# A change to a kernel

A Trainium2 kernel in raw Bass. Each change is traced through the code before it is run; then its result is given, and at the end why.

## The inputs

From the reference program:

~~~python
kernel_name = 'mk_macaron_d1_jaxref_r8_b28879'
_drawn_inputs = setup_inputs
def setup_inputs(seed: int=0):
    np.random.seed(seed)
    _w = jnp.asarray
    def _L0_attn_setup():
        import jax, jax.numpy as jnp
        import numpy as np
        D_MODEL = 256
        D_HEAD = 128
        N_HEADS = 16
        D_LATENT = 64
        B = 2
        S = 256
        key = jax.random.key(seed)
        ks = jax.random.split(key, 6)
        sc = 0.02
        return {'x': jax.random.normal(ks[0], (B, S, D_MODEL), jnp.float32), 'W_down': jax.random.normal(ks[1], (D_LATENT, D_MODEL), jnp.float32) * sc, 'W_uk': jax.random.normal(ks[2], (N_HEADS * D_HEAD, D_LATENT), jnp.float32) * sc, 'W_uv': jax.random.normal(ks[3], (N_HEADS * D_HEAD, D_LATENT), jnp.float32) * sc, 'W_q': jax.random.normal(ks[4], (N_HEADS * D_HEAD, D_MODEL), jnp.float32) * sc, 'W_o': jax.random.normal(ks[5], (D_MODEL, N_HEADS * D_HEAD), jnp.float32) * sc}
    _L0_attn_in = _L0_attn_setup()
    def _L0_ffn_setup():
        import jax, jax.numpy as jnp
        import numpy as np
        import math
        NUM_EXPERTS = 12
        TOP_K = 2
        CAP_FACTOR = 1.25
        key = jax.random.key(seed)
        k0, k1, k2, k3, k4 = jax.random.split(key, 5)
        B, S, H, F = (4, 512, 256, 32)
        hidden_states = jax.random.normal(k0, (B, S, H), jnp.float32)
        gate_w = jax.random.normal(k1, (NUM_EXPERTS, H), jnp.float32) * 0.02
        w1 = jax.random.normal(k2, (NUM_EXPERTS, F, H), jnp.float32) * 0.02
        w2 = jax.random.normal(k3, (NUM_EXPERTS, H, F), jnp.float32) * 0.02
        w3 = jax.random.normal(k4, (NUM_EXPERTS, F, H), jnp.float32) * 0.02
        return dict(hidden_states=hidden_states, gate_w=gate_w, w1=w1, w2=w2, w3=w3)
    _L0_ffn_in = _L0_ffn_setup()
    _d = {'L0_attn_x': _L0_attn_in['x'], 'L0_attn_W_down': _L0_attn_in['W_down'], 'L0_attn_W_uk': _L0_attn_in['W_uk'], 'L0_attn_W_uv': _L0_attn_in['W_uv'], 'L0_attn_W_q': _L0_attn_in['W_q'], 'L0_attn_W_o': _L0_attn_in['W_o'], 'L0_ffn_gate_w': _L0_ffn_in['gate_w'], 'L0_ffn_w1': _L0_ffn_in['w1'], 'L0_ffn_w2': _L0_ffn_in['w2'], 'L0_ffn_w3': _L0_ffn_in['w3']}
    _x0 = _d['L0_attn_x']
    _d['L0_attn_x'] = jax.random.normal(jax.random.fold_in(jax.random.key(seed), 1), (2, 512, 256), dtype=_x0.dtype)
    del _x0
    return _d
def setup_inputs(seed=0):
    import zlib
    import numpy as np
    out = dict(_drawn_inputs(seed))
    spreads = {}
    factors = {'L0_attn_W_down': 7.206,
     'L0_attn_W_uk': 8.0,
     'L0_attn_W_uv': 6.324,
     'L0_attn_W_q': 8.0,
     'L0_attn_W_o': 6.436,
     'L0_ffn_gate_w': 8.0,
     'L0_ffn_w1': 8.0,
     'L0_ffn_w2': 8.0,
     'L0_ffn_w3': 8.0}
    for name, (base, spread) in spreads.items():
        noise = np.random.default_rng([zlib.crc32(name.encode()), seed]).standard_normal(out[name].shape)
        drawn = base * np.exp(spread * noise) if base else spread * noise
        out[name] = jnp.asarray(drawn.astype(out[name].dtype))
    for name, factor in factors.items():
        out[name] = (out[name] * factor).astype(out[name].dtype)
    return out
~~~

## The kernel

This version passes the check below. Parts that the changes do not touch are left out, as marked.

~~~python
import concourse.bass as bass
from concourse import mybir
from contextlib import ExitStack
def bass_macaron_moe_mla_moe(
    nc: bass.Bass,
    x_in: bass.AP,
    W_down: bass.AP,
    W_uk: bass.AP,
    W_uv: bass.AP,
    W_q: bass.AP,
    W_o: bass.AP,
    gate_w: bass.AP,
    w1: bass.AP,
    w2: bass.AP,
    w3: bass.AP,
    out: bass.AP,
):
    F32 = mybir.dt.float32
    BF16 = mybir.dt.bfloat16
    FP16 = mybir.dt.float16
    I32 = mybir.dt.int32
    ALU = mybir.AluOpType
    ACT = mybir.ActivationFunctionType
    AX = mybir.AxisListType
    P = 128
    B, SEQ, D = x_in.shape
    T = B * SEQ
    NB = T // P
    SB = SEQ // P
    DC = D // P
    HALF = T // 2
    HB = HALF // P
    E, F, _ = w1.shape
    EF = E * F
    FC = EF // P
    EPC = P // F
    CAP = -(-T * 5 // (E * 4))
    LAT = W_down.shape[0]
    H = W_uk.shape[0] // P
    NP = H // 2
    SCALE = 1.0 / float(P) ** 0.5
    EPS = 1e-5
    HUGE = 1.5e38
    HEAD_UNITS = [[(0, 2, 0), (0, 0, 3 * P)], [(0, 3, 0)], [(0, 1, 0), (1, 1, 2 * P)],
                  [(1, 2, 0), (1, 0, 3 * P)], [(1, 3, 0)]]
    HU = len(HEAD_UNITS)
    UNITS = 2 * HU
    LAST_UNIT = [2, 4]
    SCORE_BANK = [0, 1, 7, 2, 0, 1, 2, 0, 1, 7]
    HELD_BY = [-3, -2, -1, -4, 0, 1, 3, 4, 5, None]
    OUT_BANK = [2, 0, 1, 7, 3, 2, 5, 4]
    x_d = x_in.rearrange("b s d -> (b s) d").rearrange("(n p) d -> p n d", p=P)
    out_d = out.rearrange("b s d -> (b s) d").rearrange("(n p) d -> p n d", p=P)
    ctx = ExitStack()
    with ctx:
        def sb(name, shape, dt):
            return ctx.enter_context(nc.sbuf_tensor(name, shape, dt))
        def sem(name):
            return ctx.enter_context(nc.semaphore(name))
        ident = sb("ident", [P, P], F32)
# ... lines 61 to 67 left out
        X = sb("X", [P, NB, D], F32)
# ... lines 69 to 121 left out
        uc = wqo[:, :, :].rearrange("p a n -> p (a n)").bitcast(BF16).rearrange("p (h t) -> p h t", h=H)
        woT_buf = sb("woT_buf", [P, 2, H * D], BF16)
        woT = [woT_buf[:, part, :].rearrange("p (h d) -> p h d", h=H) for part in range(2)]
        c_hi = woT_buf[:, :, :].rearrange("p a n -> p (a n)").rearrange("p (i n c) -> p i n c", i=NP, n=NB)
        wuv_hl = [sb("wuv_hi", [P, H, LAT], BF16), sb("wuv_lo", [P, H, LAT], BF16)]
        c_lo = ffn_buf[:, :, :].rearrange("p a n -> p (a n)").bitcast(BF16).rearrange("p (i n c) -> p i n c", i=NP, n=NB)
# ... lines 128 to 130 left out
        latT_lo = sb("latT_lo", [P, T], BF16)
        lat = sb("lat", [P, NB, 2 * LAT + 1], BF16)
        stage = sb("stage", [P, 2, T], BF16)
        prob = sb("prob", [P, 2, SEQ], F32)
        pT_hi = sb("pT_hi", [P, 2, SEQ], FP16)
        pT_lo = sb("pT_lo", [P, 2, SEQ], FP16)
        nmax = sb("nmax", [P, UNITS, 2], F32)
        rsum = sb("rsum", [P, B, SB], F32)
        craw = sb("craw", [P, B, SB, LAT], F32)
        cst = sb("cst", [P, B, SB, LAT], F32)
        bank = [ctx.enter_context(nc.psum_tensor(f"bank{i}", [P, 512], F32)) for i in range(8)]
# ... lines 142 to 186 left out
        n_lo = sem("n_lo")
# ... lines 188 to 190 left out
        u_ps = sem("u_ps")
        u_hi = sem("u_hi")
        u_lo = sem("u_lo")
        u_moved = [sem(f"u_moved{t}") for t in range(2)]
        s_ps = sem("s_ps")
        max_ready = sem("max_ready")
        prob_ready = sem("prob_ready")
        pT_ps = sem("pT_ps")
        pThi_ready = sem("pThi_ready")
        pTlo_ready = sem("pTlo_ready")
        ctx_ps = sem("ctx_ps")
        rsum_ready = sem("rsum_ready")
        ctx_free = sem("ctx_free")
        cst_ready = sem("cst_ready")
        chi_ready = sem("chi_ready")
        clo_ready = sem("clo_ready")
        chi_last = sem("chi_last")
        clo_last = sem("clo_last")
        cT_early = sem("cT_early")
        cT_mid = sem("cT_mid")
# ... lines 211 to 223 left out
        N_W = 2 * DC + 3
        GATE_AT = D + DC * LAT
        def tokens(t):
            return slice(t * HALF, (t + 1) * HALF)
        def blk(n):
            return slice(n * P, (n + 1) * P)
        def beyond(i, j):
            return isinstance(i, int) and i * UNITS + j >= NP * UNITS
        @block.sync
        def _(sp):
            sp.dma_start(X[:, 0:HB // 2, :], x_d[:, 0:HB // 2, :]).then_inc(ld["x0"], 16)
            sp.dma_start(w3n[:, :, :], w3.rearrange("e f d -> (e f) d").rearrange("(j p) d -> p j d", p=P)).then_inc(ld["w3"], 16)
            sp.dma_start(gaten[:, :], gate_w).then_inc(ld["gate"], 16)
            for c in range(DC):
                sp.dma_start(w2n[:, c, :].rearrange("p (e f) -> p e f", e=E),
                             w2[:, blk(c), :].rearrange("e p f -> p e f")).then_inc(ld["w2"], 16)
            sp.dma_start(wdn[:, :], W_down).then_inc(ld["wd"], 16)
            sp.dma_start(wq, W_q.rearrange("(h p) d -> p h d", p=P)).then_inc(ld["wq"], 16)
            sp.dma_start(wuk[:, :, :], W_uk.rearrange("(h p) l -> p h l", p=P)).then_inc(ld["wuk"], 16)
            sp.dma_start(wo, W_o.rearrange("(c p) n -> p c n", p=P)).then_inc(ld["wo"], 16)
            sp.dma_start(wuv[:, :, :], W_uv.rearrange("(h p) l -> p h l", p=P)).then_inc(ld["wuv"], 16)
            sp.wait_ge(woT_hi, 8)
            def transpose_context(i, first, until, done):
                for part, c in enumerate((c_hi, c_lo)):
                    sp.dma_start_transpose(cT[:, i, part, first:until, :],
                                           c[:, i, first:until, :].rearrange("p n c -> p (n c)")).then_inc(done, 16)
            for i in range(NP):
                for t in range(2):
                    sp.wait_ge(u_lo, i * 2 + (t + 1))
                    for side in range(2):
                        for part in range(2):
                            sp.dma_start(uc[LAT * part:LAT * (part + 1), i * 2 + side:i * 2 + side + 1, tokens(t)],
                                         stage[LAT * side:LAT * (side + 1), part:part + 1, tokens(t)]).then_inc(u_moved[t], 16)
                if i >= 2:
                    sp.wait_ge(clo_ready, B + 2 * B * (i - 1))
                    transpose_context(i - 2, 0, NB, cT_early)
            sp.wait_ge(clo_ready, B + 2 * B * (NP - 1))
            transpose_context(NP - 2, 0, NB, cT_mid)
            for b in range(B):
                sp.wait_ge(clo_ready, B + 2 * B * (NP - 1) + b + 1)
                sp.wait_ge(clo_last, b + 1)
                transpose_context(NP - 1, SB * b, SB * (b + 1), cT_last[b])
            for n in range(NB):
                sp.wait_ge(x_added[2], n + 1)
                sp.dma_start(out_d[:, n, :], X[:, n, :]).then_inc(stored, 16)
            sp.wait_ge(stored, 16 * NB)
        @block.gpsimd
        def _(pool):
            nc.gpsimd.memset(onesb[:, :], 1.0).then_inc(ones_ready, 1)
            nc.gpsimd.memset(ident[:, :], 0.0)
            nc.gpsimd.memset(tri[:, :], 1.0)
# ... lines 275 to 296 left out
            def ffn(L):
                for c in range(DC):
                    pool.wait_ge(xT_32[L], c + 1)
                    nc.gpsimd.tensor_tensor(xT_lo[:, c, tokens(0)], xT[:, c, :], xT_hi[:, c, tokens(0)],
                                            ALU.subtract).then_inc(xTlo_ready[2 * L], 1)
                if L == 0:
                    pool.wait_ge(w_lo, N_W + 1)
                    nc.gpsimd.tensor_copy(gate_parts[:, :, 0, :], gateT[:, :, :]).then_inc(gate_step, 1)
                    pool.wait_ge(gate_step, 1)
                    nc.gpsimd.tensor_tensor(gate_rest[:, :, :], gateT[:, :, :], gate_parts[:, :, 0, :], ALU.subtract).then_inc(gate_step, 1)
                    pool.wait_ge(gate_step, 2)
                    nc.gpsimd.tensor_copy(gate_parts[:, :, 1, :], gate_rest[:, :, :]).then_inc(gate_step, 1)
                    pool.wait_ge(gate_step, 3)
                    nc.gpsimd.tensor_tensor(gate_parts[:, :, 2, :], gate_rest[:, :, :], gate_parts[:, :, 1, :], ALU.subtract).then_inc(gate_step, 1)
                for s in (0, 1, 3):
                    t, j = divmod(s, FC)
                    pool.wait_ge(hThi_ready[L], s + 1)
                    nc.gpsimd.tensor_tensor(hT_lo[:, j, tokens(t)], g[:, j, tokens(t)], hT_hi[:, j, tokens(t)],
                                            ALU.subtract).then_inc(hTlo_pool[L], 1)
            ffn(0)
            pool.wait_ge(ld["wuv"], 16)
            nc.gpsimd.tensor_copy(wuv_hl[0][:, :, :], wuv[:, :, :]).then_inc(wuv_hi, 1)
            pool.wait_ge(wuv_hi, 1)
            nc.gpsimd.tensor_tensor(wuv_hl[1][:, :, :], wuv[:, :, :], wuv_hl[0][:, :, :], ALU.subtract).then_inc(wuv_lo, 1)
            pool.wait_ge(n_hi, 4)
            def divide_context(i, side):
                for b in range(B):
                    of_head = slice(LAT * side, LAT * (side + 1))
                    pool.wait_ge(rsum_ready, i * (2 * B) + (side * B + b + 1))
                    pool.wait_ge(ctx_free, i * (2 * B) + (side * B + B + b + 1))
                    nc.gpsimd.tensor_tensor(cst[:, b, :, :], craw[:, b, :, :],
                                            rsum[:, b, :].unsqueeze(2).to_broadcast([P, SB, LAT]), ALU.mult).then_inc(cst_ready, 1)
                    pool.wait_ge(cst_ready, i * (2 * B) + (side * B + b + 1))
                    hi, lo = (c[:, bass.ds(i, 1), SB * b:SB * (b + 1), of_head].rearrange("p i n l -> p (i n) l") for c in (c_hi, c_lo))
                    nc.gpsimd.tensor_copy(hi, cst[:, b, :, :]).then_inc(chi_ready, 1)
                    pool.wait_ge(chi_ready, i * (2 * B) + (side * B + b + 1))
                    nc.gpsimd.tensor_tensor(lo, cst[:, b, :, :], hi, ALU.subtract).then_inc(clo_ready, 1)
            with pool.Fori(0, NP - 1) as i:
                for side in range(2):
                    divide_context(i, side)
            divide_context(NP - 1, 0)
            ffn(1)
        @block.scalar
        def _(act):
            act.dma_start(X[:, HB // 2:HB, :], x_d[:, HB // 2:HB, :]).then_inc(ld["x0"], 16)
            act.dma_start(w1n[:, :, :], w1.rearrange("e f d -> (e f) d").rearrange("(j p) d -> p j d", p=P)).then_inc(ld["w1"], 16)
            act.dma_start(X[:, HB:NB, :], x_d[:, HB:NB, :]).then_inc(ld["x1"], 16)
            def layernorm_std(i, t):
                act.wait_ge(var_ready[i], t + 1)
                half = slice(t * HB, (t + 1) * HB)
                nc.scalar.activation(std[:, half], ve[:, half], ACT.Sqrt).then_inc(std_ready[i], 1)
# ... lines 348 to 354 left out
            def ffn(L):
                def copy_h1(s):
                    act.wait_ge(h_ps[L], s + 1)
                    if s >= 2:
                        act.wait_ge(z_ready[L], s - 1)
                    nc.scalar.copy(h1c[:, s % 2, :], bank[2 * (s % 2)][:, :]).then_inc(h1_ready[L], 1)
                def silu(s):
                    t, j = divmod(s, FC)
                    act.wait_ge(z_ready[L], s + 1)
                    nc.scalar.activation(g[:, j, tokens(t)], g[:, j, tokens(t)], ACT.Silu).then_inc(silu_ready[L], 1)
                def split_h(s):
                    t, j = divmod(s, FC)
                    act.wait_ge(hw_ready[L], s + 1)
                    nc.scalar.copy(hT_hi[:, j, tokens(t)], g[:, j, tokens(t)]).then_inc(hThi_ready[L], 1)
                copy_h1(0)
                split_xT(L, 1)
                copy_h1(1)
                silu(0)
                silu(1)
                act.wait_ge(dlt_ready[L], 1)
                nc.scalar.activation(share[:, 0, :], dlt[:, :], ACT.Tanh, scale=-0.5)
                nc.scalar.activation(share[:, 1, :], dlt[:, :], ACT.Tanh, scale=0.5).then_inc(share_ready[L], 1)
                copy_h1(2)
                copy_h1(3)
                silu(2)
                silu(3)
                split_h(0)
                split_h(1)
                copy_h1(4)
                silu(4)
                split_h(2)
                copy_h1(5)
                silu(5)
                for s in range(3, 2 * FC):
                    split_h(s)
# ... lines 390 to 405 left out
            for k in range(2 * DC):
                t, c = divmod(k, DC)
                act.wait_ge(xT_ps[1], k + 1)
                nc.scalar.copy(xT_hi[:, c, tokens(t)], bank[k][:, :]).then_inc(xThi_ready[1], 1)
            def split_woT(k):
                act.wait_ge(woT_ps, k + 1)
                nc.scalar.copy(woT[0][:, 2 * k:2 * k + 2, :].rearrange("p h d -> p (h d)"), bank[4 + k % 3][:, :]).then_inc(woT_hi, 1)
            def split_N(k):
                act.wait_ge(n_ps, k + 1)
                nc.scalar.copy(Nv[0][:, 2 * k:2 * k + 2, :].rearrange("p h d -> p (h d)"), bank[3 + k][:, :]).then_inc(n_hi, 1)
            def split_queries(i, t):
                if not isinstance(i, int):
                    act.wait_ge(u_moved[t], i * 64)
                act.wait_ge(u_ps, i * 2 + (t + 1))
                nc.scalar.copy(stage[:, 0, tokens(t)], bank[7][:, :]).then_inc(u_hi, 1)
            def exponent(i, j):
                u = j % UNITS
                act.wait_ge(max_ready, i * UNITS + (j + 1))
                for n, (b, q, at) in enumerate(HEAD_UNITS[u % HU]):
                    cols = slice(at, at + P * (q + 1))
                    last = nc.scalar.activation(prob[:, u % 2, cols], bank[SCORE_BANK[u]][:, cols], ACT.Exp,
                                                bias=nmax[:, u, n:n + 1])
                last.then_inc(prob_ready, 1)
            def split(i, j):
                act.wait_ge(pT_ps, i * UNITS + (j + 1))
                nc.scalar.copy(pT_hi[:, j % 2, :], bank[3 + j % 2][:, :]).then_inc(pThi_ready, 1)
            def attention_step(i, j, queries=True):
                if not beyond(i, j + 3):
                    exponent(i, j + 3)
                if queries and j in (1, 3):
                    split_queries(i + 1, j // 2)
                if not beyond(i, j + 2):
                    split(i, j + 2)
            for k in range(3):
                split_woT(k)
# ... lines 441 to 443 left out
            for t in range(2):
                act.wait_ge(lat_ps, t + 1)
                nc.scalar.copy(latT_hi[:, tokens(t)], bank[t][:, :]).then_inc(lat_hi, 1)
            split_queries(0, 1)
            act.wait_ge(lat_ps, 3)
            nc.scalar.copy(lat[:, :, 0:LAT], bank[2][:, :].rearrange("p (n l) -> p n l", n=NB)).then_inc(lat_hi, 1)
            for k in range(4):
                split_N(k)
            exponent(0, 0)
            exponent(0, 1)
            split(0, 0)
            exponent(0, 2)
            split(0, 1)
            attention_step(0, 0)
            with act.Fori(0, NP - 1) as i:
                for j in range(1, UNITS + 1):
                    attention_step(i, j)
            for j in range(1, UNITS - 2):
                attention_step(NP - 1, j, queries=False)
            def split_last_context(b):
                act.wait_ge(ctx_free, (H - 1) * B + B + b + 1)
                nc.scalar.copy(c_hi[:, NP - 1, SB * b:SB * (b + 1), LAT:2 * LAT], cst[:, b, :, :]).then_inc(chi_last, 1)
            split_last_context(0)
            split_last_context(1)
# ... lines 468 to 472 left out
        def _(dve):
# ... lines 474 to 512 left out
            def over_experts(v):
                return v.unsqueeze(2).to_broadcast([P, NB, E])
# ... lines 515 to 613 left out
            def split_woT(k):
                dve.wait_ge(woT_hi, k + 1)
                hi, lo = (w[:, 2 * k:2 * k + 2, :].rearrange("p h d -> p (h d)") for w in woT)
                nc.vector.tensor_tensor(lo, bank[4 + k % 3][:, :], hi, ALU.subtract).then_inc(woT_lo, 1)
            def split_N(k):
                dve.wait_ge(n_hi, k + 1)
                hi, lo = (m[:, 2 * k:2 * k + 2, :].rearrange("p h d -> p (h d)") for m in Nv)
                nc.vector.tensor_tensor(lo, bank[3 + k][:, :], hi, ALU.subtract).then_inc(n_lo, 1)
            def split_queries(i, t):
                dve.wait_ge(u_hi, i * 2 + (t + 1))
                nc.vector.tensor_tensor(stage[:, 1, tokens(t)], bank[7][:, :], stage[:, 0, tokens(t)],
                                        ALU.subtract).then_inc(u_lo, 1)
            def row_max(i, j):
                u = j % UNITS
                dve.wait_ge(s_ps, i * UNITS + (j + 1))
                parts = HEAD_UNITS[u % HU]
                src = bank[SCORE_BANK[u]]
                if len({q for _, q, _ in parts}) == 1:
                    last = nc.vector.tensor_reduce(nmax[:, u, 0:len(parts)], src[:, :].rearrange("p (a n) -> p a n", a=len(parts)),
                                                   AX.X, ALU.max, negate=True)
                else:
                    for n, (b, q, at) in enumerate(parts):
                        last = nc.vector.tensor_reduce(nmax[:, u, n:n + 1], src[:, at:at + P * (q + 1)], AX.X, ALU.max, negate=True)
                last.then_inc(max_ready, 1)
            def split(i, j):
                dve.wait_ge(pThi_ready, i * UNITS + (j + 1))
                nc.vector.tensor_tensor(pT_lo[:, j % 2, :], bank[3 + j % 2][:, :], pT_hi[:, j % 2, :],
                                        ALU.subtract).then_inc(pTlo_ready, 1)
            def take_context(i, side, b):
                src = bank[5 + b][:, 0:SB * (LAT + 1)].rearrange("p (q l) -> p q l", q=SB)
                dve.wait_ge(clo_ready, i * (2 * B) + (side * B + 1 + b))
                dve.wait_ge(ctx_ps, i * (2 * B) + (side * B + b + 1))
                nc.vector.reciprocal(rsum[:, b, :], src[:, :, LAT]).then_inc(rsum_ready, 1)
                nc.vector.tensor_copy(craw[:, b, :, :], src[:, :, 0:LAT]).then_inc(ctx_free, 1)
            def normalise_last(b):
                src = bank[5 + b][:, 0:SB * (LAT + 1)].rearrange("p (q l) -> p q l", q=SB)
                dve.wait_ge(clo_ready, (H - 1) * B + 1 + b)
                dve.wait_ge(ctx_ps, (H - 1) * B + b + 1)
                nc.vector.reciprocal(rsum[:, b, :], src[:, :, LAT]).then_inc(rsum_ready, 1)
                dve.wait_ge(rsum_ready, (H - 1) * B + b + 1)
                nc.vector.tensor_tensor(cst[:, b, :, :], src[:, :, 0:LAT],
                                        rsum[:, b, :].unsqueeze(2).to_broadcast([P, SB, LAT]), ALU.mult).then_inc(ctx_free, 1)
            def attention_step(i, j, queries=True):
                side, unit = divmod(j - 1, HU)
                if j and unit in LAST_UNIT:
                    take_context(i, side, LAST_UNIT.index(unit))
                if not beyond(i, j + 1):
                    split(i, j + 1)
                if not beyond(i, j + 4):
                    row_max(i, j + 4)
                if queries and j in (1, 3):
                    split_queries(i + 1, j // 2)
            for k in range(3):
                split_woT(k)
            split_queries(0, 0)
            for k in range(3, 8):
                split_woT(k)
            for t in range(2):
                dve.wait_ge(lat_hi, t + 1)
                nc.vector.tensor_tensor(latT_lo[:, tokens(t)], bank[t][:, :], latT_hi[:, tokens(t)],
                                        ALU.subtract).then_inc(lat_lo, 1)
            split_queries(0, 1)
            dve.wait_ge(lat_hi, 3)
            nc.vector.tensor_tensor(lat[:, :, LAT + 1:2 * LAT + 1], bank[2][:, :].rearrange("p (n l) -> p n l", n=NB),
                                    lat[:, :, 0:LAT], ALU.subtract).then_inc(lat_lo, 1)
            nc.vector.memset(rsum[:, :, :], 0.0).then_inc(ctx_free, B)
            nc.vector.memset(cst[:, :, :, :], 0.0).then_inc(clo_ready, B)
            for k in range(4):
                split_N(k)
            for j in range(4):
                row_max(0, j)
            split(0, 0)
            attention_step(0, 0)
            with dve.Fori(0, NP - 1) as i:
                for j in range(1, UNITS + 1):
                    attention_step(i, j)
            for j in range(1, UNITS - 2):
                attention_step(NP - 1, j, queries=False)
            def split_last_context(b):
                dve.wait_ge(chi_last, b + 1)
                hi, lo = (c[:, NP - 1, SB * b:SB * (b + 1), LAT:2 * LAT] for c in (c_hi, c_lo))
                nc.vector.tensor_tensor(lo, cst[:, b, :, :], hi, ALU.subtract).then_inc(clo_last, 1)
            def add_attention(n):
                dve.wait_ge(attn_ps, n + 1)
                nc.vector.tensor_tensor(X[:, n, :], X[:, n, :], bank[OUT_BANK[n]][:, 0:D], ALU.add).then_inc(x_added[1], 1)
# ... lines 699 to 715 left out
        def _(pe):
            mm = nc.tensor.matmul
            def split_product(dst, left, right, K, start=True, stop=True):
                terms = [(0, 0, k) for k in range(K)] + [(0, 1, k) for k in range(K)] + [(1, 0, k) for k in range(K)]
                for n, (a, b, k) in enumerate(terms):
                    last = mm(dst, left(k)[a], right(k)[b], start=start and n == 0, stop=stop and n == len(terms) - 1)
                return last
# ... lines 723 to 728 left out
            def ffn(L):
                HIDDEN = [(0, n, w, k) for n in range(2) for w in range(2) for k in range(DC)]
                HI = len(HIDDEN)
# ... lines 732 to 773 left out
                FIRST, SECOND = (slice(k * NB * E, (k + 1) * NB * E) for k in range(2))
# ... lines 775 to 790 left out
                def positions():
                    rank_within(1, False, True).then_inc(pos_ps[L], 1)
# ... lines 793 to 876 left out
            def transpose_W_o(k):
                if k < 3:
                    pe.wait_ge(m_lo, k + 1)
                else:
                    pe.wait_ge(woT_lo, k - 2)
                for h in range(2):
                    for c in range(DC):
                        at = D * h + P * c
                        last = nc.tensor.transpose(bank[4 + k % 3][:, at:at + P], wo[:, c, blk(2 * k + h)], ident[:, :])
                last.then_inc(woT_ps, 1)
            def queries(i, t):
                if not (isinstance(i, int) and t == 0):
                    pe.wait_ge(u_lo, i * 2 + t)
                split_product(bank[7][:, :],
                              lambda k: [m[:, k, bass.ds(i * 2, 2), :].rearrange("p h l -> p (h l)") for m in Mq],
                              lambda k: [xT_hi[:, k, tokens(t)], xT_lo[:, k, tokens(t)]], DC).then_inc(u_ps, 1)
            def scores(i, j):
                u = j % UNITS
                first_use = {0: 0, 2: 1}
                if u in first_use:
                    pe.wait_ge(u_moved[first_use[u]], i * 64 + 64 * (j // UNITS + 1))
                if HELD_BY[u] is None:
                    if not (isinstance(i, int) and i == NP - 1):
                        pe.wait_ge(u_lo, i * 2 + 4)
                else:
                    held = HELD_BY[u] + j - u
                    if not (isinstance(i, int) and i * UNITS + held < 0):
                        pe.wait_ge(prob_ready, i * UNITS + (held + 1))
                dst = bank[SCORE_BANK[u]]
                for n, (b, q, at) in enumerate(HEAD_UNITS[u % HU]):
                    cols = slice(at, at + P * (q + 1))
                    keys = slice(SEQ * b, SEQ * b + P * (q + 1))
                    queries_of = uc[:, i * 2 + j // HU, SEQ * b + P * q:SEQ * b + P * (q + 1)]
                    mm(dst[:, cols], queries_of, latT_hi[:, keys], start=True, stop=False)
                    mm(dst[:, cols], queries_of, latT_lo[:, keys], start=False, stop=False)
                    last = mm(dst[:, cols][:, P * q:], identb[:, :], maskneg[:, :], start=False, stop=True)
                last.then_inc(s_ps, 1)
            def transposes(i, j):
                pe.wait_ge(prob_ready, i * UNITS + (j + 1))
                if not (isinstance(i, int) and i == 0 and j < 2):
                    pe.wait_ge(pTlo_ready, i * UNITS + (j - 1))
                for k in range(SB):
                    last = nc.tensor.transpose(bank[3 + j % 2][:, blk(k)], prob[:, j % 2, blk(k)], ident[:, :])
                last.then_inc(pT_ps, 1)
            def context(i, j):
                unit = j % HU
                if unit == 0 or unit == 2:
                    pe.wait_ge(ctx_free, i * (2 * B) + (j // HU * B + unit // 2 + 1))
                pe.wait_ge(pTlo_ready, i * UNITS + (j + 1))
                for b, q, at in HEAD_UNITS[unit]:
                    dst = bank[5 + b][:, q * (LAT + 1):(q + 1) * (LAT + 1)]
                    for k in range(q + 1):
                        n = SB * b + k
                        p_hi, p_lo = (p[:, j % 2, at + P * k:at + P * (k + 1)] for p in (pT_hi, pT_lo))
                        mm(dst, p_hi, lat[:, n, 0:LAT + 1], start=(k == 0), stop=False)
                        mm(dst[:, 0:LAT], p_hi, lat[:, n, LAT + 1:2 * LAT + 1], start=False, stop=False)
                        last = mm(dst, p_lo, lat[:, n, 0:LAT + 1], start=False, stop=(k == q))
                if unit in LAST_UNIT:
                    last.then_inc(ctx_ps, 1)
            def attention_step(i, j, with_queries=True):
                if with_queries and j in (1, 3):
                    queries(i + 1, j // 2)
                if not beyond(i, j + 4):
                    scores(i, j + 4)
                context(i, j)
                if not beyond(i, j + 2):
                    transposes(i, j + 2)
            for k in range(3):
                transpose_W_o(k)
# ... lines 946 to 967 left out
                                         lambda _: [w[:, 4 * k + h, :] for w in wuv_hl],
                                         lambda _: [w[:, 4 * k + h, :] for w in woT], 1)
                last.then_inc(n_ps, 1)
            pe.wait_ge(lat_lo, 3)
            for j in range(3):
                scores(0, j)
            pe.wait_ge(n_lo, 4)
            transposes(0, 0)
            scores(0, 3)
            transposes(0, 1)
            attention_step(0, 0)
            with pe.Fori(0, NP - 1) as i:
                for j in range(1, UNITS + 1):
                    attention_step(i, j)
            TERMS = [(0, 0), (0, 1), (1, 0)]
            def project(n, first, until):
                for i in range(first, until):
                    for part, w in TERMS:
                        last = mm(bank[OUT_BANK[n]][:, 0:D], cT[:, i, part, n, :], Nv[w][:, i, :],
                                  start=(i == 0 and (part, w) == TERMS[0]), stop=(i == NP - 1 and (part, w) == TERMS[-1]))
                if until == NP:
                    last.then_inc(attn_ps, 1)
            for j in range(1, UNITS):
                attention_step(NP - 1, j, with_queries=False)
            pe.wait_ge(cT_early, 16 * 2 * (NP - 2))
            for n in range(HB):
                project(n, 0, NP - 2)
            pe.wait_ge(cT_mid, 16 * 2)
            pe.wait_ge(cT_last[0], 16 * 2)
            for n in range(HB):
# ... lines 998 to 1007 left out
_INS = ['L0_attn_x', 'L0_attn_W_down', 'L0_attn_W_uk', 'L0_attn_W_uv', 'L0_attn_W_q', 'L0_attn_W_o',
        'L0_ffn_gate_w', 'L0_ffn_w1', 'L0_ffn_w2', 'L0_ffn_w3']
_OUTS = [((2, 512, 256), 'float32')]
def kernel(**inputs):
# ... lines 1012 to 1017 left out
    for name in _INS:
        a = _np.ascontiguousarray(inputs[name])
        arrays[f"in_{name}_dram"] = a
        args.append(nc.dram_tensor(f"in_{name}_dram", a.shape, _mybir.dt.from_np(a.dtype), kind="ExternalInput").ap())
    for i, (shape, dtype) in enumerate(_OUTS):
        dt = _mybir.dt.from_np(_np.dtype(dtype))
        args.append(nc.dram_tensor(f"out_{i}_dram", shape, dt, kind="ExternalOutput").ap())
# ... lines 1025 to 1029 left out
~~~

## The check

Each version is built for the chip and then run in the instruction-level simulator with its race detector on. The run must end, and the outputs must be finite and agree with the reference within bounds. A version can fail by a data race, a semaphore race, a deadlock, NaN or inf, wrong values, a read of memory that it has not written, or a refusal by the build. The simulator fills memory that was never written with NaN and refuses most reads of bytes that still belong to an earlier tile.

## Change 1, to the kernel above

~~~diff
--- before.py
+++ after.py
@@ -46,8 +46,13 @@
     HU = len(HEAD_UNITS)
     UNITS = 2 * HU
     LAST_UNIT = [2, 4]
-    SCORE_BANK = [0, 1, 7, 2, 0, 1, 2, 0, 1, 7]
-    HELD_BY = [-3, -2, -1, -4, 0, 1, 3, 4, 5, None]
+    SCORE_BANK = [0, 1, 7, 2, 0, 1, 2, 0, 1, 2]
+    HELD_BY = [-3, -2, None, -1, 0, 1, 3, 4, 5, 6]
+    LEAD = 7
+    BY_DMA = [1, 3, 6, 8]
+    BY_PE = [u for u in range(UNITS) if u not in BY_DMA]
+    ND, NPE = len(BY_DMA), len(BY_PE)
+    PROBS = 5
     OUT_BANK = [2, 0, 1, 7, 3, 2, 5, 4]
     x_d = x_in.rearrange("b s d -> (b s) d").rearrange("(n p) d -> p n d", p=P)
     out_d = out.rearrange("b s d -> (b s) d").rearrange("(n p) d -> p n d", p=P)
@@ -131,7 +136,9 @@
         latT_lo = sb("latT_lo", [P, T], BF16)
         lat = sb("lat", [P, NB, 2 * LAT + 1], BF16)
         stage = sb("stage", [P, 2, T], BF16)
-        prob = sb("prob", [P, 2, SEQ], F32)
+        prob = sb("prob", [P, PROBS, SEQ], F32)
+        prob_hl = sb("prob_hl", [P, 2, 2, SEQ], FP16)
+        turned = sb("turned", [P, 2, 2, SEQ], FP16)
         pT_hi = sb("pT_hi", [P, 2, SEQ], FP16)
         pT_lo = sb("pT_lo", [P, 2, SEQ], FP16)
         nmax = sb("nmax", [P, UNITS, 2], F32)
@@ -195,6 +202,10 @@
         s_ps = sem("s_ps")
         max_ready = sem("max_ready")
         prob_ready = sem("prob_ready")
+        prob_hi = sem("prob_hi")
+        prob_lo = sem("prob_lo")
+        prob_turned = [sem(f"prob_turned{r}") for r in range(2)]
+        turned_used = sem("turned_used")
         pT_ps = sem("pT_ps")
         pThi_ready = sem("pThi_ready")
         pTlo_ready = sem("pTlo_ready")
@@ -227,6 +238,9 @@
             return slice(t * HALF, (t + 1) * HALF)
         def blk(n):
             return slice(n * P, (n + 1) * P)
+        def in_order(units, i, j):
+            assert j % UNITS in units
+            return i * len(units) + (j // UNITS * len(units) + units.index(j % UNITS))
         def beyond(i, j):
             return isinstance(i, int) and i * UNITS + j >= NP * UNITS
         @block.sync
@@ -247,18 +261,38 @@
                 for part, c in enumerate((c_hi, c_lo)):
                     sp.dma_start_transpose(cT[:, i, part, first:until, :],
                                            c[:, i, first:until, :].rearrange("p n c -> p (n c)")).then_inc(done, 16)
+            def move_queries(i, t):
+                sp.wait_ge(u_lo, i * 2 + (t + 1))
+                for side in range(2):
+                    for part in range(2):
+                        sp.dma_start(uc[LAT * part:LAT * (part + 1), i * 2 + side:i * 2 + side + 1, tokens(t)],
+                                     stage[LAT * side:LAT * (side + 1), part:part + 1, tokens(t)]).then_inc(u_moved[t], 16)
+            def turn_probabilities(i, j):
+                d = in_order(BY_DMA, i, j)
+                sp.wait_ge(prob_lo, d + 1)
+                if d >= 2:
+                    sp.wait_ge(turned_used, d - 1)
+                for part in range(2):
+                    sp.dma_start_transpose(turned[:, d % 2, part, :].rearrange("p (k q) -> p k q", k=SB),
+                                           prob_hl[:, d % 2, part, :]).then_inc(prob_turned[d % 2], 16)
+            for i in range(2):
+                for t in range(2):
+                    move_queries(i, t)
+            for j in BY_DMA[:2]:
+                turn_probabilities(0, j)
             for i in range(NP):
-                for t in range(2):
-                    sp.wait_ge(u_lo, i * 2 + (t + 1))
-                    for side in range(2):
-                        for part in range(2):
-                            sp.dma_start(uc[LAT * part:LAT * (part + 1), i * 2 + side:i * 2 + side + 1, tokens(t)],
-                                         stage[LAT * side:LAT * (side + 1), part:part + 1, tokens(t)]).then_inc(u_moved[t], 16)
-                if i >= 2:
-                    sp.wait_ge(clo_ready, B + 2 * B * (i - 1))
-                    transpose_context(i - 2, 0, NB, cT_early)
-            sp.wait_ge(clo_ready, B + 2 * B * (NP - 1))
-            transpose_context(NP - 2, 0, NB, cT_mid)
+                turn_probabilities(i, 6)
+                if 0 < i < NP - 1:
+                    move_queries(i + 1, 1)
+                turn_probabilities(i, 8)
+                if i > 0:
+                    sp.wait_ge(clo_ready, B + 2 * B * i)
+                    transpose_context(i - 1, 0, NB, cT_mid if i == NP - 1 else cT_early)
+                if i < NP - 1:
+                    turn_probabilities(i + 1, 1)
+                    turn_probabilities(i + 1, 3)
+                if i < NP - 2:
+                    move_queries(i + 2, 0)
             for b in range(B):
                 sp.wait_ge(clo_ready, B + 2 * B * (NP - 1) + b + 1)
                 sp.wait_ge(clo_last, b + 1)
@@ -319,22 +353,39 @@
             pool.wait_ge(wuv_hi, 1)
             nc.gpsimd.tensor_tensor(wuv_hl[1][:, :, :], wuv[:, :, :], wuv_hl[0][:, :, :], ALU.subtract).then_inc(wuv_lo, 1)
             pool.wait_ge(n_hi, 4)
-            def divide_context(i, side):
-                for b in range(B):
-                    of_head = slice(LAT * side, LAT * (side + 1))
-                    pool.wait_ge(rsum_ready, i * (2 * B) + (side * B + b + 1))
-                    pool.wait_ge(ctx_free, i * (2 * B) + (side * B + B + b + 1))
-                    nc.gpsimd.tensor_tensor(cst[:, b, :, :], craw[:, b, :, :],
-                                            rsum[:, b, :].unsqueeze(2).to_broadcast([P, SB, LAT]), ALU.mult).then_inc(cst_ready, 1)
-                    pool.wait_ge(cst_ready, i * (2 * B) + (side * B + b + 1))
-                    hi, lo = (c[:, bass.ds(i, 1), SB * b:SB * (b + 1), of_head].rearrange("p i n l -> p (i n) l") for c in (c_hi, c_lo))
-                    nc.gpsimd.tensor_copy(hi, cst[:, b, :, :]).then_inc(chi_ready, 1)
-                    pool.wait_ge(chi_ready, i * (2 * B) + (side * B + b + 1))
-                    nc.gpsimd.tensor_tensor(lo, cst[:, b, :, :], hi, ALU.subtract).then_inc(clo_ready, 1)
+            def divide_context(i, side, b):
+                of_head = slice(LAT * side, LAT * (side + 1))
+                pool.wait_ge(rsum_ready, i * (2 * B) + (side * B + b + 1))
+                pool.wait_ge(ctx_free, i * (2 * B) + (side * B + B + b + 1))
+                nc.gpsimd.tensor_tensor(cst[:, b, :, :], craw[:, b, :, :],
+                                        rsum[:, b, :].unsqueeze(2).to_broadcast([P, SB, LAT]), ALU.mult).then_inc(cst_ready, 1)
+                pool.wait_ge(cst_ready, i * (2 * B) + (side * B + b + 1))
+                hi, lo = (c[:, bass.ds(i, 1), SB * b:SB * (b + 1), of_head].rearrange("p i n l -> p (i n) l") for c in (c_hi, c_lo))
+                nc.gpsimd.tensor_copy(hi, cst[:, b, :, :]).then_inc(chi_ready, 1)
+                pool.wait_ge(chi_ready, i * (2 * B) + (side * B + b + 1))
+                nc.gpsimd.tensor_tensor(lo, cst[:, b, :, :], hi, ALU.subtract).then_inc(clo_ready, 1)
+            def low_part(i, j):
+                d = in_order(BY_DMA, i, j)
+                r = BY_DMA.index(j % UNITS) % 2
+                pool.wait_ge(prob_hi, d + 1)
+                if not (isinstance(i, int) and i == 0 and j in BY_DMA[:2]):
+                    pool.wait_ge(prob_turned[r], i * (16 * ND) + 32 * ((j // UNITS * ND + BY_DMA.index(j % UNITS)) // 2))
+                nc.gpsimd.tensor_tensor(prob_hl[:, r, 1, :], prob[:, j % PROBS, :], prob_hl[:, r, 0, :],
+                                        ALU.subtract).then_inc(prob_lo, 1)
+            for j in (1, 3, 6):
+                low_part(0, j)
             with pool.Fori(0, NP - 1) as i:
-                for side in range(2):
-                    divide_context(i, side)
-            divide_context(NP - 1, 0)
+                low_part(i, 8)
+                divide_context(i, 0, 0)
+                low_part(i, UNITS + 1)
+                divide_context(i, 0, 1)
+                low_part(i, UNITS + 3)
+                divide_context(i, 1, 0)
+                low_part(i, UNITS + 6)
+                divide_context(i, 1, 1)
+            low_part(NP - 1, 8)
+            for b in range(B):
+                divide_context(NP - 1, 0, b)
             ffn(1)
         @block.scalar
         def _(act):
@@ -414,27 +465,39 @@
                 act.wait_ge(n_ps, k + 1)
                 nc.scalar.copy(Nv[0][:, 2 * k:2 * k + 2, :].rearrange("p h d -> p (h d)"), bank[3 + k][:, :]).then_inc(n_hi, 1)
             def split_queries(i, t):
-                if not isinstance(i, int):
+                if not (isinstance(i, int) and i == 0):
                     act.wait_ge(u_moved[t], i * 64)
                 act.wait_ge(u_ps, i * 2 + (t + 1))
                 nc.scalar.copy(stage[:, 0, tokens(t)], bank[7][:, :]).then_inc(u_hi, 1)
             def exponent(i, j):
                 u = j % UNITS
                 act.wait_ge(max_ready, i * UNITS + (j + 1))
+                if (u - PROBS) % UNITS in BY_DMA and not (isinstance(i, int) and i == 0 and j < PROBS):
+                    act.wait_ge(prob_lo, in_order(BY_DMA, i, j - PROBS) + 1)
                 for n, (b, q, at) in enumerate(HEAD_UNITS[u % HU]):
                     cols = slice(at, at + P * (q + 1))
-                    last = nc.scalar.activation(prob[:, u % 2, cols], bank[SCORE_BANK[u]][:, cols], ACT.Exp,
+                    last = nc.scalar.activation(prob[:, u % PROBS, cols], bank[SCORE_BANK[u]][:, cols], ACT.Exp,
                                                 bias=nmax[:, u, n:n + 1])
                 last.then_inc(prob_ready, 1)
+            def high_part(i, j):
+                d = BY_DMA.index(j % UNITS)
+                act.wait_ge(prob_ready, i * UNITS + (j + 1))
+                if not (isinstance(i, int) and i == 0 and j in BY_DMA[:2]):
+                    act.wait_ge(prob_turned[d % 2], i * (16 * ND) + 32 * ((j // UNITS * ND + d) // 2))
+                nc.scalar.copy(prob_hl[:, d % 2, 0, :], prob[:, j % PROBS, :]).then_inc(prob_hi, 1)
             def split(i, j):
-                act.wait_ge(pT_ps, i * UNITS + (j + 1))
-                nc.scalar.copy(pT_hi[:, j % 2, :], bank[3 + j % 2][:, :]).then_inc(pThi_ready, 1)
+                n = in_order(BY_PE, i, j)
+                r = BY_PE.index(j % UNITS) % 2
+                act.wait_ge(pT_ps, n + 1)
+                nc.scalar.copy(pT_hi[:, r, :], bank[3 + r][:, :]).then_inc(pThi_ready, 1)
             def attention_step(i, j, queries=True):
-                if not beyond(i, j + 3):
-                    exponent(i, j + 3)
-                if queries and j in (1, 3):
-                    split_queries(i + 1, j // 2)
-                if not beyond(i, j + 2):
+                if not beyond(i, j + LEAD - 1):
+                    exponent(i, j + LEAD - 1)
+                    if (j + LEAD - 1) % UNITS in BY_DMA:
+                        high_part(i, j + LEAD - 1)
+                if queries and j in (8, 10):
+                    split_queries(i + 2, (j - 8) // 2)
+                if not beyond(i, j + 2) and (j + 2) % UNITS in BY_PE:
                     split(i, j + 2)
             for k in range(3):
                 split_woT(k)
@@ -449,16 +512,21 @@
             nc.scalar.copy(lat[:, :, 0:LAT], bank[2][:, :].rearrange("p (n l) -> p n l", n=NB)).then_inc(lat_hi, 1)
             for k in range(4):
                 split_N(k)
-            exponent(0, 0)
-            exponent(0, 1)
+            for t in range(2):
+                split_queries(1, t)
+            for j in range(LEAD - 1):
+                exponent(0, j)
+                if j in BY_DMA:
+                    high_part(0, j)
             split(0, 0)
-            exponent(0, 2)
-            split(0, 1)
-            attention_step(0, 0)
-            with act.Fori(0, NP - 1) as i:
-                for j in range(1, UNITS + 1):
+            for j in range(8):
+                attention_step(0, j)
+            with act.Fori(0, NP - 2) as i:
+                for j in range(8, 8 + UNITS):
                     attention_step(i, j)
-            for j in range(1, UNITS - 2):
+            for j in range(8, 8 + UNITS):
+                attention_step(NP - 2, j, queries=False)
+            for j in range(8, UNITS):
                 attention_step(NP - 1, j, queries=False)
             def split_last_context(b):
                 act.wait_ge(ctx_free, (H - 1) * B + B + b + 1)
@@ -636,8 +704,10 @@
                         last = nc.vector.tensor_reduce(nmax[:, u, n:n + 1], src[:, at:at + P * (q + 1)], AX.X, ALU.max, negate=True)
                 last.then_inc(max_ready, 1)
             def split(i, j):
-                dve.wait_ge(pThi_ready, i * UNITS + (j + 1))
-                nc.vector.tensor_tensor(pT_lo[:, j % 2, :], bank[3 + j % 2][:, :], pT_hi[:, j % 2, :],
+                n = in_order(BY_PE, i, j)
+                r = BY_PE.index(j % UNITS) % 2
+                dve.wait_ge(pThi_ready, n + 1)
+                nc.vector.tensor_tensor(pT_lo[:, r, :], bank[3 + r][:, :], pT_hi[:, r, :],
                                         ALU.subtract).then_inc(pTlo_ready, 1)
             def take_context(i, side, b):
                 src = bank[5 + b][:, 0:SB * (LAT + 1)].rearrange("p (q l) -> p q l", q=SB)
@@ -657,12 +727,12 @@
                 side, unit = divmod(j - 1, HU)
                 if j and unit in LAST_UNIT:
                     take_context(i, side, LAST_UNIT.index(unit))
-                if not beyond(i, j + 1):
+                if not beyond(i, j + 1) and (j + 1) % UNITS in BY_PE:
                     split(i, j + 1)
-                if not beyond(i, j + 4):
-                    row_max(i, j + 4)
-                if queries and j in (1, 3):
-                    split_queries(i + 1, j // 2)
+                if not beyond(i, j + LEAD):
+                    row_max(i, j + LEAD)
+                if queries and j in (8, 10):
+                    split_queries(i + 2, (j - 8) // 2)
             for k in range(3):
                 split_woT(k)
             split_queries(0, 0)
@@ -680,14 +750,19 @@
             nc.vector.memset(cst[:, :, :, :], 0.0).then_inc(clo_ready, B)
             for k in range(4):
                 split_N(k)
-            for j in range(4):
+            for t in range(2):
+                split_queries(1, t)
+            for j in range(LEAD):
                 row_max(0, j)
             split(0, 0)
-            attention_step(0, 0)
-            with dve.Fori(0, NP - 1) as i:
-                for j in range(1, UNITS + 1):
+            for j in range(8):
+                attention_step(0, j)
+            with dve.Fori(0, NP - 2) as i:
+                for j in range(8, 8 + UNITS):
                     attention_step(i, j)
-            for j in range(1, UNITS - 2):
+            for j in range(8, 8 + UNITS):
+                attention_step(NP - 2, j, queries=False)
+            for j in range(8, UNITS - 1):
                 attention_step(NP - 1, j, queries=False)
             def split_last_context(b):
                 dve.wait_ge(chi_last, b + 1)
@@ -885,8 +960,10 @@
                         last = nc.tensor.transpose(bank[4 + k % 3][:, at:at + P], wo[:, c, blk(2 * k + h)], ident[:, :])
                 last.then_inc(woT_ps, 1)
             def queries(i, t):
-                if not (isinstance(i, int) and t == 0):
+                if not (isinstance(i, int) and i == 0 and t == 0):
                     pe.wait_ge(u_lo, i * 2 + t)
+                if not isinstance(i, int) and t == 0:
+                    pe.wait_ge(prob_ready, i * UNITS - UNITS + 3)
                 split_product(bank[7][:, :],
                               lambda k: [m[:, k, bass.ds(i * 2, 2), :].rearrange("p h l -> p (h l)") for m in Mq],
                               lambda k: [xT_hi[:, k, tokens(t)], xT_lo[:, k, tokens(t)]], DC).then_inc(u_ps, 1)
@@ -896,8 +973,7 @@
                 if u in first_use:
                     pe.wait_ge(u_moved[first_use[u]], i * 64 + 64 * (j // UNITS + 1))
                 if HELD_BY[u] is None:
-                    if not (isinstance(i, int) and i == NP - 1):
-                        pe.wait_ge(u_lo, i * 2 + 4)
+                    pe.wait_ge(u_lo, i * 2 + (j // UNITS * 2 + 2))
                 else:
                     held = HELD_BY[u] + j - u
                     if not (isinstance(i, int) and i * UNITS + held < 0):
@@ -912,34 +988,44 @@
                     last = mm(dst[:, cols][:, P * q:], identb[:, :], maskneg[:, :], start=False, stop=True)
                 last.then_inc(s_ps, 1)
             def transposes(i, j):
+                n = in_order(BY_PE, i, j)
+                r = BY_PE.index(j % UNITS) % 2
                 pe.wait_ge(prob_ready, i * UNITS + (j + 1))
-                if not (isinstance(i, int) and i == 0 and j < 2):
-                    pe.wait_ge(pTlo_ready, i * UNITS + (j - 1))
+                if not (isinstance(i, int) and n < 2):
+                    pe.wait_ge(pTlo_ready, n - 1)
                 for k in range(SB):
-                    last = nc.tensor.transpose(bank[3 + j % 2][:, blk(k)], prob[:, j % 2, blk(k)], ident[:, :])
+                    last = nc.tensor.transpose(bank[3 + r][:, blk(k)], prob[:, j % PROBS, blk(k)], ident[:, :])
                 last.then_inc(pT_ps, 1)
             def context(i, j):
-                unit = j % HU
+                unit, u = j % HU, j % UNITS
                 if unit == 0 or unit == 2:
                     pe.wait_ge(ctx_free, i * (2 * B) + (j // HU * B + unit // 2 + 1))
-                pe.wait_ge(pTlo_ready, i * UNITS + (j + 1))
+                if u in BY_DMA:
+                    d = BY_DMA.index(u)
+                    pe.wait_ge(prob_turned[d % 2], i * (16 * ND) + 32 * ((j // UNITS * ND + d) // 2 + 1))
+                    parts = [turned[:, d % 2, part, :] for part in range(2)]
+                else:
+                    pe.wait_ge(pTlo_ready, in_order(BY_PE, i, j) + 1)
+                    parts = [p[:, BY_PE.index(u) % 2, :] for p in (pT_hi, pT_lo)]
                 for b, q, at in HEAD_UNITS[unit]:
                     dst = bank[5 + b][:, q * (LAT + 1):(q + 1) * (LAT + 1)]
                     for k in range(q + 1):
                         n = SB * b + k
-                        p_hi, p_lo = (p[:, j % 2, at + P * k:at + P * (k + 1)] for p in (pT_hi, pT_lo))
+                        p_hi, p_lo = (p[:, at + P * k:at + P * (k + 1)] for p in parts)
                         mm(dst, p_hi, lat[:, n, 0:LAT + 1], start=(k == 0), stop=False)
                         mm(dst[:, 0:LAT], p_hi, lat[:, n, LAT + 1:2 * LAT + 1], start=False, stop=False)
                         last = mm(dst, p_lo, lat[:, n, 0:LAT + 1], start=False, stop=(k == q))
+                if u in BY_DMA:
+                    last.then_inc(turned_used, 1)
                 if unit in LAST_UNIT:
                     last.then_inc(ctx_ps, 1)
             def attention_step(i, j, with_queries=True):
-                if with_queries and j in (1, 3):
-                    queries(i + 1, j // 2)
-                if not beyond(i, j + 4):
-                    scores(i, j + 4)
+                if with_queries and j in (8, 10):
+                    queries(i + 2, (j - 8) // 2)
+                if not beyond(i, j + LEAD):
+                    scores(i, j + LEAD)
                 context(i, j)
-                if not beyond(i, j + 2):
+                if not beyond(i, j + 2) and (j + 2) % UNITS in BY_PE:
                     transposes(i, j + 2)
             for k in range(3):
                 transpose_W_o(k)
@@ -968,17 +1054,21 @@
                                          lambda _: [w[:, 4 * k + h, :] for w in wuv_hl],
                                          lambda _: [w[:, 4 * k + h, :] for w in woT], 1)
                 last.then_inc(n_ps, 1)
+            for t in range(2):
+                queries(1, t)
             pe.wait_ge(lat_lo, 3)
-            for j in range(3):
+            for j in range(LEAD):
                 scores(0, j)
-            pe.wait_ge(n_lo, 4)
-            transposes(0, 0)
-            scores(0, 3)
-            transposes(0, 1)
-            attention_step(0, 0)
-            with pe.Fori(0, NP - 1) as i:
-                for j in range(1, UNITS + 1):
+                if j == 2:
+                    pe.wait_ge(n_lo, 4)
+                    transposes(0, 0)
+            for j in range(8):
+                attention_step(0, j)
+            with pe.Fori(0, NP - 2) as i:
+                for j in range(8, 8 + UNITS):
                     attention_step(i, j)
+            for j in range(8, 8 + UNITS):
+                attention_step(NP - 2, j, with_queries=False)
             TERMS = [(0, 0), (0, 1), (1, 0)]
             def project(n, first, until):
                 for i in range(first, until):
@@ -987,7 +1077,7 @@
                                   start=(i == 0 and (part, w) == TERMS[0]), stop=(i == NP - 1 and (part, w) == TERMS[-1]))
                 if until == NP:
                     last.then_inc(attn_ps, 1)
-            for j in range(1, UNITS):
+            for j in range(8, UNITS):
                 attention_step(NP - 1, j, with_queries=False)
             pe.wait_ge(cT_early, 16 * 2 * (NP - 2))
             for n in range(HB):
~~~

### Trace

1. Hunks in order.
   - Constants: SCORE_BANK unit 9 moves from bank 7 to 2; HELD_BY[2]=None, [3]=-1, [9]=6; LEAD=7, BY_DMA, BY_PE, PROBS=5.
   - SBUF: prob has 5 slots; new prob_hl and turned (FP16, 4 KiB per partition each). prob grows by 6 KiB. The full total cannot be formed.
   - Semaphores: prob_hi, prob_lo, prob_turned[2], turned_used.
   - SP: move_queries and turn_probabilities, reordered.
   - Pool: divide_context per b, interleaved with low_part.
   - ACT: exponent runs 6 ahead, plus high_part; split over BY_PE; split_queries two pairs ahead, with pair 1 in the prologue.
   - DVE: split over BY_PE, row_max 7 ahead, pair 1 queries in the prologue.
   - PE: waits in queries, scores, transposes and context; a new prologue and loop ranges.

2. Constants. NP=8, UNITS=10, HU=5, SB=4. Bank users over one period: bank 0 has units 0, 4, 7; bank 1 has 1, 5, 8; bank 2 has 3, 6, 9; bank 7 has 2 and the queries. Predecessors are 0←7 (-3), 1←8 (-2), 3←9 (-1), 4←0, 5←1, 6←3, 7←4, 8←5, 9←6. Every numeric HELD_BY entry agrees. Unit 2, whose `HELD_BY` entry is None, waits `u_lo` in place of prob_ready.

3. prob slots. Does exponent(j) overwrite unit j-5 too early? A DMA unit is covered by `act.wait_ge(prob_lo, in_order(BY_DMA, i, j - PROBS) + 1)`. For a PE unit, ACT step j-7 ends with split(j-5), which waits pT_ps before exponent(j) at step j-6. In the prologue exponent(0,5) comes before split(0,0), but it waits max_ready 6, hence s_ps 6. PE issues transposes(0,0) before scores(0,5), and the Trainium skill on TensorE says matmuls complete in program order. Slot 0 is therefore free. Each unit fills 512 columns (384+128, 512, 256+256), so every read sees written bytes.

4. prob_hl and turned. high_part(0,6) has d=2 and waits prob_turned[0] ≥ 32, reached after both transfers of unit 1. Unit 8 waits prob_turned[1] ≥ 32. Unit 11 has index 4 and waits prob_turned[0] ≥ 64. low_part uses the same numbers. context for unit 1 waits 32, unit 6 waits 64, unit 11 waits 96. SP waits turned_used d-1, so slot d%2 is consumed first. The next pair of transfers on one parity needs prob_lo, which follows waits on the full earlier count, so no partial fill can mix. Both parts are 2-byte, 128 partitions, SBUF destinations, and all transposes are issued by SP, so the two-stream corruption does not arise. These close.

5. SP order. t=0 moves cover pairs 0, 1, then 2..7 at i=0..5; t=1 covers 0, 1, then 2..7 at i=1..6. cT_early gets i=1..6, which is 6 pairs ×32 = 192, matching `16 * 2 * (NP - 2)`. cT_mid gets 32. At i, the wait clo_ready 2+4i needs pair i-1 finished; Pool reaches that after low_part(i,6), whose wait needs turn(i,1), issued in the earlier trip. turn(i,8) needs low_part(i,8), which follows that division. No cycle appears.

6. Steady bank 7. In trip i, queries(i+2,0) at step 8 waits prob_ready (i+2)*10-7 = 10i+13, the exponent of unit 2 of pair i+1, the previous user. ACT has issued unit 12 by step 6, so this can be met. queries(i+2,1) waits u_lo 2(i+2)+1. scores at step 15 is unit 22: `pe.wait_ge(u_lo, i * 2 + (j // UNITS * 2 + 2))` gives 2i+6, the last split of pair i+2. For i=5 this is 16 = 2×8. For unit 12 at step 5 it gives 4, covering pair 1. All correct.

7. Prologue bank 7. PE now runs `for t in range(2): queries(1, t)` before any scores. The u_lo sequence is (0,0)→1, (0,1)→2, (1,0)→3, (1,1)→4. queries(1,0) waits 2 and queries(1,1) waits 3, then writes bank 7 and raises u_ps to 4. ACT then does `nc.scalar.copy(stage[:, 0, tokens(t)], bank[7][:, :])` and DVE subtracts from bank 7, raising u_lo to 4. Next on PE come lat_lo 3, scores(0,0) on bank 0, scores(0,1) on bank 1, and scores(0,2) on bank 7.
   What does scores(0,2) wait for? u_moved[1] ≥ 0+64, supplied by pair 0's four transfers, and u_lo ≥ 0+(0*2+2) = 2. Value 2 is already passed. Value 4 is what the readers of queries(1,1) produce.

8. Could another wait close it? lat_lo 3 is raised by DVE before its split_queries(1, t). n_lo 4 also precedes those splits on DVE, and its wait sits after scores(0,2) in `if j == 2:`. scores(0,0) and (0,1) have held = -3 and -2, so the prob_ready wait is skipped; u_moved[0] ≥ 64 is also pair 0. The strongest u_lo knowledge on PE is 3. ACT's split_queries(1,1) waits u_moved[1] ≥ 64 and u_ps 4, neither of which holds PE back. Thus the matmul of scores(0,2) into `bank[7]` is unordered with ACT's and DVE's reads of that bank for pair 1, half 1. Only two score units (six matmuls) separate them, against an ACT copy followed by a DVE subtract. The Trainium skill on PSUM also calls a TensorE write beside a reader in one bank and quadrant a collision.

9. Remaining places. transposes wait pTlo_ready n-1: for unit 4 (n=2) that is 1, unit 0's low part, so bank 3 is free; and context(0,0) is earlier on PE than transposes(0,4), so pT_hi slot 0 is read before its overwrite. The ending: DVE steps to 8 inclusive split unit 9 and take side 1's contexts no further than before, leaving batches to normalise_last in an omitted part. Some lines there are left out and are not judged.

10. Weighing. The new slots, transposes and loop counts hold. The fault is in straight-line prologue code: scores(0,2) accepts u_lo 2 where pair 1's queries make 4 the needed value. The missing order exists on every schedule. If the overwrite lands early, values would also be wrong, but the race comes first. The forecast is a data race on PSUM bank 7, PE write against ACT and DVE reads.

Verdict before the run: it fails with a data race (chance of passing: 4 in 100).

### Result

The version failed with a data race.

~~~text
PsumBankConflict: PSUM bank conflict (core 0): Activation READ(bank7) and the earlier PE WRITE(bank7) both use PSUM bank 7, partitions 0-31, and nothing orders them: the earlier instruction is PE instruction #492 and engine Activation is only synchronized with PE instructions through #477.
Prior Instruction I-2169 :  PE Matmult out=[dt.float32@bank7_set+384:[[512, 128], [1, 128]]] in=[dt.bfloat16@maskneg_set:[[128, 128], [1, 128]], dt.bfloat16@identb_set:[[128, 128], [1, 128]]] start_tensor_calc=False stop_tensor_calc=True tile_size=(128, 128) tile_position=(0, 0)  update:S[s_ps]++1
Current Instruction I-645 : ACT TensorCopy wait:S[u_ps]>=4 out=[dt.bfloat16@stage_set+512:[[2048, 128], [1, 512]]] in=[dt.float32@bank7_set:[[512, 128], [1, 512]]]  update:S[u_hi]++1
~~~

## Trying a fix

Step 7 found it: PE's ungated write to bank7, ending `update:S[s_ps]++1`, is scores(0, 2); ACT's copy with `S[u_ps]>=4` reads queries(1, 1). That unit must wait u_lo 4. The patch also removes DVE's separate extra step (NP - 1, 8).

~~~diff
--- before.py
+++ after.py
@@ -763,6 +763,4 @@
             for j in range(8, 8 + UNITS):
                 attention_step(NP - 2, j, queries=False)
-            for j in range(8, UNITS - 1):
-                attention_step(NP - 1, j, queries=False)
             def split_last_context(b):
                 dve.wait_ge(chi_last, b + 1)
@@ -974,5 +972,5 @@
                     pe.wait_ge(u_moved[first_use[u]], i * 64 + 64 * (j // UNITS + 1))
                 if HELD_BY[u] is None:
-                    pe.wait_ge(u_lo, i * 2 + (j // UNITS * 2 + 2))
+                    pe.wait_ge(u_lo, i * 2 + (4 if j == 2 else j // UNITS * 2 + 2))
                 else:
                     held = HELD_BY[u] + j - u
~~~

The copies raising u_lo to 4 need only pair 0's moves and earlier PE work, so the wait closes. DVE originally stopped at (7, 7), already reached through (NP - 2, 17). Step (7, 8) repeats `split(7, 9)` and takes a context meant for `normalise_last(0)`, which likely stand in left-out lines. Removing it restores the counts of pTlo_ready and ctx_free. Left-out ending lines remain the main risk; success looks likely. Chance of passing: 84 in 100.

The patched version passed the check.

The run confirms the two edits together; neither was run alone, nor on a chip. The new wait cures the reported fault, giving up the overlap of `scores(0, 2)` with pair 1's readers; queueing `queries(1, t)` behind that unit's readers could serve instead, but only if the `split_queries(1, t)` calls on ACT and DVE move behind those readers too, since they now stand before `exponent(0, 2)` and `row_max(0, 2)` and the engines would otherwise wait for each other. That was not run. The removed loop's duplicates were partly guessed from left-out lines.

## Why change 1 failed

The deciding rule is in the message and the Trainium skill's PSUM page: engines sharing a bank and quadrant must be ordered. Before the change no `queries(1, t)` preceded `scores(0, 2)`; those ran at steps 1 and 3, so the last bank 7 readers were pair 0's, at `u_lo` 2.

A second fault follows from the printed counts: a step must not be performed twice, since its extra increments let later waits pass early. No run reported it, and the calls that would repeat the step's work stand in left-out lines.

A chip could be harmed by the first: if the accesses overlap, the collision raises an error and corrupts reads, and even without one, scores that land early replace the queries (not run).

The trace in hindsight. Steps 7 and 8 decided it: needed 4, waited 2. Step 8 is false in "six matmuls": units 0 and 1 make 6 + 3 = 9. Step 9 is false in "take side 1's contexts no further than before": DVE formerly ended at step 7. Now `range(8, UNITS - 1)` adds step 8, which calls `take_context(NP - 1, 1, 0)` and raises `ctx_free` to 33, the value `split_last_context(0)` awaits on ACT, without writing `cst`. The trace missed this second fault, so step 10 is also false where it says that the loop counts hold; the patched version drops that loop. Its effect was not run by itself, and `normalise_last`'s calls are left out. The first result shows PE unsynchronized with the reading ACT copy, settling the doubt about another wait. The patched version's pass bears out the rotation in steps 3 to 6, on the simulator only.

To carry over. When work that borrows a shared PSUM bank is moved ahead of another user of that bank, recount the later user's wait against the newest readers, in the prologue as well as the loop. When loop ranges shift, also list which steps the tail adds.
